# A change to a kernel

A Trainium2 kernel in raw Bass for eight cores. Each change is traced through the code before it is run; then its result is given, and at the end why.

## The inputs

From the reference program:

~~~python
kernel_name = 'mk_seq_preln_d1_jaxref_1024_d74f6b'
def setup_inputs(seed: int = 0):
    np.random.seed(seed)
    _w = jnp.asarray
    def _L0_attn_setup():
        import math
        import jax, jax.numpy as jnp
        import numpy as np
        HEADS = 16
        REL_WINDOW = 128
        key = jax.random.key(seed)
        k1, k2, k3, k4, k5 = jax.random.split(key, 5)
        b, s, d = (2, 2048, 1024)
        hd = d // HEADS
        R = 2 * REL_WINDOW + 1
        return {'x': jax.random.normal(k1, (b, s, d), dtype=jnp.float32), 'Wqkv': jax.random.normal(k2, (3 * d, d), dtype=jnp.float32) * (1.0 / math.sqrt(d)), 'bqkv': jax.random.normal(k3, (3 * d,), dtype=jnp.float32) * 0.02, 'Wr': jax.random.normal(k4, (R, hd), dtype=jnp.float32) * (1.0 / math.sqrt(hd)), 'br': jax.random.normal(k5, (R,), dtype=jnp.float32) * 0.02}
    _L0_attn_in = _L0_attn_setup()
    def _L0_ffn_setup():
        import jax, jax.numpy as jnp
        import numpy as np
        H_DIM, E_DIM = (1024, 512)
        N_SHARED, N_ROUTED, TOP_K = (2, 16, 4)
        B, S = (4, 2048)
        key = jax.random.key(seed)
        ks = jax.random.split(key, 6)
        sc = 1.0 / np.sqrt(H_DIM)
        ec = 1.0 / np.sqrt(E_DIM)
        return {'x': jax.random.normal(ks[0], (B, S, H_DIM), dtype=jnp.float32), 'shared_up': jax.random.uniform(ks[1], (N_SHARED, E_DIM, H_DIM), jnp.float32, -sc, sc), 'shared_down': jax.random.uniform(ks[2], (N_SHARED, H_DIM, E_DIM), jnp.float32, -ec, ec), 'routed_up': jax.random.uniform(ks[3], (N_ROUTED, E_DIM, H_DIM), jnp.float32, -sc, sc), 'routed_down': jax.random.uniform(ks[4], (N_ROUTED, H_DIM, E_DIM), jnp.float32, -ec, ec), 'router_w': jax.random.uniform(ks[5], (N_ROUTED, H_DIM), jnp.float32, -sc, sc)}
    _L0_ffn_in = _L0_ffn_setup()
    _d = {
        "L0_attn_x": _L0_attn_in["x"],
        "L0_attn_Wqkv": _L0_attn_in["Wqkv"],
        "L0_attn_bqkv": _L0_attn_in["bqkv"],
        "L0_attn_Wr": _L0_attn_in["Wr"],
        "L0_attn_br": _L0_attn_in["br"],
        "L0_ffn_shared_up": _L0_ffn_in["shared_up"],
        "L0_ffn_shared_down": _L0_ffn_in["shared_down"],
        "L0_ffn_routed_up": _L0_ffn_in["routed_up"],
        "L0_ffn_routed_down": _L0_ffn_in["routed_down"],
        "L0_ffn_router_w": _L0_ffn_in["router_w"],
    }
    _x0 = _d["L0_attn_x"]
    _d["L0_attn_x"] = jax.random.normal(jax.random.fold_in(jax.random.key(seed), 1), (4, 4096, 1024), dtype=_x0.dtype)
    del _x0
    return _d
~~~

## The kernel

This version passes the check below. Parts that the changes do not touch are left out, as marked.

~~~python
import contextlib
import numpy as np
import ml_dtypes
import concourse.bass as bass
import concourse.mybir as mybir
from concourse.bass_utils import run_bass_kernel_spmd
F32 = mybir.dt.float32
BF16 = mybir.dt.bfloat16
AF = mybir.ActivationFunctionType
ALU = mybir.AluOpType
AX = mybir.AxisListType
BF = ml_dtypes.bfloat16
H, HD, D, S, NQ = 16, 64, 1024, 4096, 2048
NKC, NQT, NE, ED = 32, 16, 18, 512
NG = 32
EPS = 1e-5
MSLACK = 24.0
VR, VL, VO, VB = 0, 1, 2, 3
def band_piece(kc, qt):
    p = (kc if kc != 31 else -1) - qt + 1
    return p if 0 <= p < 3 else None
BAND = (20, 22, 24, 26, 28, 30)
def kc_at(c):
    q4, i = 4 * (c // NKC % 4), c % NKC
    if i in BAND:
        return (q4 - 1 + BAND.index(i)) % NKC
    return (q4 + 5 + i - sum(b < i for b in BAND)) % NKC
def rp_step(g, j):
    return (2 if g == 0 else 22 if g == 1 else (g - 1) * NKC + 13) + 2 * j
def score_banks():
    qk, rp, had, k = {}, {}, [None] * 3, 0
    for c in range(NG * NKC):
        n = 3 if c < (NG - 1) * NKC else 2
        k = k % n
        qk[c] = (k, had[k])
        had[k] = ("exp", c)
        k += 1
        for g in (0, c // NKC + 1):
            for j in range(4):
                if g < NG and rp_step(g, j) == c:
# ... lines 41 to 45 left out
def up_at(th, e, i):
    if e < 2:
        return th * 144 + i // 4 * 8 + e * 4 + i % 4
    return th * 144 + e * 8 + i
def down_at(th, e, i):
    if e < 2:
        return th * 288 + i // 8 * 16 + e * 8 + i % 8
    return th * 288 + e * 16 + i
def q_spans(qblk, kc):
    out = []
    for j in range(4):
        qt = qblk * 4 + j
        if band_piece(kc, qt) is not None:
            v = VB
        elif kc >= 16:
            v = VO
        else:
            v = VR if kc > qt else VL
        if out and out[-1][2] == v:
            out[-1][1] = j + 1
# ... lines 66 to 68 left out
def build_program():
    nc = bass.Bass("TRN2", target_bir_lowering=False)
    es = contextlib.ExitStack()
    din = lambda n, s, dt=F32: nc.dram_tensor(n, s, dt, kind="ExternalInput")
    xT = din("xT", [D, S])
    wqT = din("wqT", [D, D]); wkT = din("wkT", [D, D]); wvT = din("wvT", [D, D])
    bq_i = din("bq", [128, 8]); bk_i = din("bk", [128, 8])
# ... lines 76 to 84 left out
    out_d = nc.dram_tensor("out", [D, NQ], F32, kind="ExternalOutput")
    k_hbm = nc.dram_tensor("k_hbm", [8, 128, S], BF16)
    q_hbm = nc.dram_tensor("q_hbm", [8, 128, NQ], BF16)
    v_hbm = nc.dram_tensor("v_hbm", [NKC, 128, D], BF16)
    e_hbm = nc.dram_tensor("e_hbm", [2, 64, NQ], BF16)
    gate_hbm = nc.dram_tensor("gate_hbm", [2, 16, 1024], BF16)
    rp_hbm = nc.dram_tensor("rp_hbm", [2, 8, 128, 512], BF16)
    sbt = lambda n, s, dt: es.enter_context(nc.sbuf_tensor(n, s, dt))
    x_own = sbt("x_own", [128, 16384], F32)
    big1 = sbt("big1", [128, 24576], BF16)
    f32s = sbt("f32s", [128, 8192], F32)
# ... lines 96 to 98 left out
    edgt = sbt("edgt", [128, 2048], F32)
    ones_bf = sbt("ones_bf", [128, 128], BF16)
    mean_bf = sbt("mean_bf", [128, 128], BF16)
    iden_bf = sbt("iden_bf", [128, 128], BF16)
# ... lines 103 to 110 left out
    wraug = sbt("wraug", [128, 512], BF16)
    scal = sbt("scal", [128, 32], F32)
    scb = sbt("scb", [128, 128], BF16)
    wrt_sb = sbt("wrt_sb", [128, 128], BF16)
    rowbf = sbt("rowbf", [128, 2048], BF16)
    X_B = bass.AP(x_own, 0, [[16384, 128], [1, 16384]]).bitcast(BF16)
    B1_F = bass.AP(big1, 0, [[24576, 128], [1, 24576]]).bitcast(F32)
    F32S_B = bass.AP(f32s, 0, [[8192, 128], [1, 8192]]).bitcast(BF16)
    wq, wk, wv = [X_B[:, i * 8192:(i + 1) * 8192] for i in range(3)]
    xslab = [x_own[:, 12288:16384], B1_F[:, 4096:8192]]
    xlnsl = [big3[:, 0:4096], big3[:, 4096:8192], big1[:, 0:4096]]
    T1 = f32c[:, 0:1024]
    BC1 = f32c[:, 1024:1536]
    BC2 = f32c[:, 1536:2048]
    sqn = f32c[0:64, 2048:4096]
    edg = edgt[0:64, :]
    kst = [bfc[:, i * 512:(i + 1) * 512] for i in range(4)]
    sqr = [bfc[:, 2048 + i * 512:2560 + i * 512] for i in range(4)]
    vstage = [F32S_B[:, 6144 + i * 1024:7168 + i * 1024] for i in range(2)]
    xsq = [F32S_B[:, 8192 + i * 512:8704 + i * 512] for i in range(2)]
    ebf = F32S_B[0:64, 8192:12288]
    kaug = [[big1[:, (b * 2 + hh) * 4096:(b * 2 + hh + 1) * 4096] for hh in range(2)]
            for b in range(2)]
    qaug = [[big1[:, 16384 + (b * 2 + hh) * 2048:16384 + (b * 2 + hh + 1) * 2048]
             for hh in range(2)] for b in range(2)]
    vaug = [F32S_B[:, b * 6144:(b + 1) * 6144] for b in range(2)]
    rpsb = F32S_B[:, 12288:16384]
    pos = [big3[:, b * 3072:(b + 1) * 3072] for b in range(2)]
# ... lines 139 to 152 left out
    MX, SM = route[:, 512:520], route[:, 520:528]
# ... lines 154 to 158 left out
    SP = [es.enter_context(nc.psum_tensor("SP0", [128, 1024], F32)),
          es.enter_context(nc.psum_tensor("SP1", [128, 1024], F32))]
    OA = es.enter_context(nc.psum_tensor("OA", [128, 512], F32))
    OB = es.enter_context(nc.psum_tensor("OB", [128, 512], F32))
    SP.append(es.enter_context(nc.psum_tensor("SP2", [128, 1024], F32)))
    PP = [SP[2][:, 0:512], SP[2][:, 512:1024]]
    qk_bank, rp_bank, st_had = score_banks()
    OO = [OA, OB]
    VP = SP[0]
    UP = [SP[0][:, 0:512], SP[0][:, 512:1024]]
    DN = [SP[1][:, 0:512], SP[1][:, 512:1024], OA[:, :], OB[:, :]]
    NRM = SP[1][0:64, 0:512]
    EDP = SP[1][0:64, 512:1024]
    def sems(names):
        return [es.enter_context(nc.semaphore(n)) for n in names.split()]
    d_const, d_w, d_wk, d_wq, d_wv, d_br, d_xo, d_e = sems(
        "d_const d_w d_wk d_wq d_wv d_br d_xo d_e")
    d_x = sems("d_x0 d_x1")
    d_vst = sems("d_vst0 d_vst1")
    d_kst = sems("d_kst0 d_kst1 d_kst2 d_kst3")
    v_rows0, t_bc0, v_bc0, v_wr2, v_mx, s_sq0, p_ones = sems(
        "v_rows0 t_bc0 v_bc0 v_wr2 v_mx s_sq0 p_ones")
    s_cast, s_sq, t_sq, v_st, v_var, s_rs, v_xln = sems(
        "s_cast s_sq t_sq v_st v_var s_rs v_xln")
    t_pr, s_pr, t_v, v_v, v_sqp, t_nrm, v_nk, s_nq, v_ed, v_km, s_km, v_e = sems(
        "t_pr s_pr t_v v_v v_sqp t_nrm v_nk s_nq v_ed v_km s_km v_e")
    d_k = sems("d_k0 d_k1")
    d_v = sems("d_v0 d_v1")
    d_q = sems("d_q0 d_q1")
    d_er = sems("d_er0 d_er1")
    d_pos = sems("d_pos0 d_pos1")
    d_rpw, t_rp, v_rp, v_patch = sems("d_rpw t_rp v_rp v_patch")
    t_qk, s_exp, t_pv, t_oa, v_oa, v_ob, v_epf = sems("t_qk s_exp t_pv t_oa v_oa v_ob v_epf")
    d_wrt, d_gst, d_out = sems("d_wrt d_gst d_out")
    d_gb = sems("d_gb0 d_gb1")
    d_wu = sems("d_wu0 d_wu1")
    d_wd = sems("d_wd0 d_wd1")
    v_c2, v_q2, s_c2, s_q2, t_s2, v_st2, v_var2, s_rs2, v_x2 = sems(
        "v_c2 v_q2 s_c2 s_q2 t_s2 v_st2 v_var2 s_rs2 v_x2")
    t_lg, v_lg, s_ex, v_g, t_gt, v_gt = sems("t_lg v_lg s_ex v_g t_gt v_gt")
    t_u, s_u, v_ac, t_d, v_d = sems("t_u s_u v_ac t_d v_d")
    pr_base = [16 * s if s < 4 else 64 + 8 * (s - 4) for s in range(9)]
    def sync_x(E, s_i):
        E.dma_start(out=xslab[s_i % 2].rearrange("p (c q) -> p c q", c=8),
                    in_=bass.AP(xT, s_i * 512, [[S, 128], [128 * S, 8], [1, 512]])
                    ).then_inc(d_x[s_i % 2], 16)
    def sync_q_rows(E, g):
        b, ch, q0 = g % 2, g // 4, (g % 4) * 512
        for hh in range(2):
            E.dma_start(out=qaug[b][hh][0:64, :].rearrange("p (v q) -> p v q", v=4),
                        in_=bass.AP(q_hbm, (ch * 128 + hh * 64) * NQ + q0,
                                    [[NQ, 64], [0, 4], [1, 512]])).then_inc(d_q[b], 16)
    def sync_e_store(E, blk):
        E.wait_ge(v_e, blk + 1)
        E.dma_start(out=bass.AP(e_hbm, blk * 512, [[NQ, 64], [64 * NQ, 2], [1, 512]]),
                    in_=ebf.rearrange("p (n q) -> p n q", n=2)[:, :, blk * 512:(blk + 1) * 512]
                    ).then_inc(d_e, 16)
    def sync_e_rows(E, g):
        b, ch, q0 = g % 2, g // 4, (g % 4) * 512
        E.wait_ge(d_e, 16 * min(g + 1, 4))
        for hh in range(2):
            E.dma_start(out=qaug[b][hh][64:66, :].rearrange("p (v q) -> p v q", v=4),
                        in_=bass.AP(e_hbm, (ch * 2 + hh) * NQ + q0,
                                    [[64 * NQ, 2], [16 * NQ, 4], [1, 512]])
                        ).then_inc(d_er[b], 16)
    def sync_pos(E, g):
        b = g % 2
        E.wait_ge(v_rp, 8 * (g + 1))
        E.dma_start(out=bass.AP(rp_hbm, b * 8 * 128 * 512,
                                [[512, 128], [128 * 512, 8], [1, 512]]),
                    in_=rpsb.rearrange("p (n r) -> p n r", n=8)).then_inc(d_rpw, 16)
        E.wait_ge(d_rpw, 16 * (g + 1))
        E.dma_start(out=pos[b].rearrange("p (n k) -> p n k", n=8),
                    in_=bass.AP(rp_hbm, b * 8 * 128 * 512 + 128,
                                [[511, 128], [128 * 512, 8], [1, 384]])
                    ).then_inc(d_pos[b], 16)
    def sync_gates(E, th):
        E.wait_ge(v_gt, 2 * (th + 1))
        E.dma_start(out=gate_hbm.ap()[th], in_=gateT[th]).then_inc(d_gst, 16)
        E.wait_ge(d_gst, 16 * (th + 1))
        for r_i in range(th * 16, th * 16 + 16):
            if r_i >= 2:
                E.wait_ge(v_ac, 8 * (r_i - 1))
            E.dma_start(out=gbc[r_i % 2], in_=bass.AP(gate_hbm, r_i * 1024, [[0, 128], [1, 1024]])
                        ).then_inc(d_gb[r_i % 2], 16)
    def sync_program(E):
        sync_x(E, 0)
        for dst, s in ((iden_bf[:, :], iden_i.ap()), (iota_sb[:, :], iota_i.ap()),
                       (nbr[:, :], nbr_i.ap()),
                       (hsel[:, :].rearrange("p (f c) -> p f c", f=8), hsel_i.ap()),
                       (bq_sb[:, :], bq_i.ap()), (bk8_sb[:, :], bk_i.ap()),
                       (f32c[0:1, 2048:3072], bv_row.ap()),
                       (bedge[0:64, :], bedge_i.ap()),
                       (f32c[0:1, 3072:3584], brpad_i.ap())):
            E.dma_start(out=dst, in_=s).then_inc(d_const, 16)
        sync_x(E, 1)
        E.wait_ge(v_rows0, 1)
        E.dma_start(out=wraug[66:67, :], in_=rowbf[0:1, 1024:1536]).then_inc(d_br, 16)
        E.dma_start(out=wraug[67:68, :], in_=rowbf[0:1, 1536:2048]).then_inc(d_br, 16)
        E.wait_ge(v_xln, 1)
        sync_x(E, 2)
        for s_i in range(8):
            for j in range(pr_base[s_i + 1] - pr_base[s_i]):
                g = pr_base[s_i] + j
                hbm = k_hbm if j < 8 else q_hbm
                E.wait_ge(s_pr, g + 1)
                E.dma_start(out=hbm.ap()[j % 8, :, s_i * 512:(s_i + 1) * 512],
                            in_=kst[g % 4]).then_inc(d_kst[g % 4], 16)
            if s_i == 1:
                E.wait_ge(d_kst[0], 16 * 3)
                E.wait_ge(p_ones, 1)
                sync_q_rows(E, 0)
            for tc in range(4):
                kc = s_i * 4 + tc
                if s_i == 7 and tc == 2:
                    sync_e_store(E, 0)
                E.wait_ge(v_v, 2 * kc + 2)
                E.dma_start(out=v_hbm.ap()[kc], in_=vstage[kc % 2]).then_inc(d_vst[kc % 2], 16)
                if tc == 2 and s_i + 3 < 8:
                    E.wait_ge(v_xln, s_i + 2)
                    sync_x(E, s_i + 3)
                if s_i == 7 and tc == 2:
                    sync_e_rows(E, 0)
        E.wait_ge(d_kst[0], 16 * 7)
        sync_q_rows(E, 1)
        sync_e_store(E, 1)
        E.wait_ge(t_v, 64)
        for c in range(8):
            E.dma_start(out=x_own[:, c * 2048:(c + 1) * 2048],
                        in_=xT.ap()[c * 128:(c + 1) * 128, 0:2048]).then_inc(d_xo, 16)
        sync_e_rows(E, 1)
        sync_pos(E, 0)
        sync_e_store(E, 2)
        sync_e_store(E, 3)
        sync_pos(E, 1)
        for i in range(4):
            E.wait_ge(d_kst[i], 16 * 24)
        for g in range(1, NG - 1):
            E.wait_ge(t_qk, NKC * g)
            sync_q_rows(E, g + 1)
            sync_e_rows(E, g + 1)
            sync_pos(E, g + 1)
        for th in range(2):
            if th == 0:
                sync_gates(E, 0)
            for i in range(16):
                c, jp = i // 2, i % 2
                q0 = th * 1024 + jp * 512
                E.wait_ge(v_d, down_at(th, NE - 1, i) + 1)
                E.dma_start(out=out_d.ap()[c * 128:(c + 1) * 128, q0:q0 + 512],
                            in_=x_own[:, c * 2048 + q0:c * 2048 + q0 + 512]).then_inc(d_out, 16)
            if th == 0:
                sync_gates(E, 1)
        E.wait_ge(d_out, 16 * 32)
    def gpsimd_k_load(E, ch):
        for hh in range(2):
            E.dma_start(out=kaug[ch % 2][hh][0:64, :],
                        in_=k_hbm.ap()[ch, hh * 64:(hh + 1) * 64, :]).then_inc(d_k[ch % 2], 16)
    def gpsimd_v_load(E, ch, lo, hi):
        va = vaug[ch % 2].rearrange("p (k c) -> p k c", c=192)
        for hh in range(2):
            E.dma_start(out=va[:, lo:hi, hh * 128:hh * 128 + 64],
                        in_=bass.AP(v_hbm, lo * 128 * D + ch * 128 + hh * 64,
                                    [[D, 128], [128 * D, hi - lo], [1, 64]])
                        ).then_inc(d_v[ch % 2], 16)
    def gpsimd_program(E):
        E.dma_start(out=wraug[0:64, :], in_=wrpadT.ap()).then_inc(d_w, 16)
        E.dma_start(out=wedge[:, :].rearrange("p (f c) -> p f c", f=8),
                    in_=wedge_i.ap()).then_inc(d_w, 16)
        E.dma_start(out=wrt_sb[:, :].rearrange("p (c r) -> p c r", c=8),
                    in_=bass.AP(wrtT, 0, [[16, 128], [128 * 16, 8], [1, 16]])).then_inc(d_wrt, 16)
        for dst, src, sem in ((wk, wkT, d_wk), (wq, wqT, d_wq), (wv, wvT, d_wv)):
            for c in range(8):
                E.dma_start(out=dst[:, c * 1024:(c + 1) * 1024],
                            in_=src.ap()[c * 128:(c + 1) * 128, :]).then_inc(sem, 16)
        E.memset(big1[64:68, 16384:24576], 1.0)
        E.drain()
        E.memset(vaug[0].rearrange("p (k c) -> p k c", c=192)[:, :, 64:128], 1.0)
        E.drain().then_inc(p_ones, 1)
        E.wait_ge(t_v, 48)
        E.memset(big1[64:66, 0:8192], 1.0)
        E.drain().then_inc(p_ones, 1)
        E.wait_ge(v_xln, 8)
        E.memset(big1[64:66, 8192:16384], 1.0)
        E.drain().then_inc(p_ones, 1)
        E.wait_ge(d_vst[0], 16 * 14)
        E.wait_ge(d_vst[1], 16 * 14)
        gpsimd_v_load(E, 0, 0, 28)
        E.wait_ge(d_kst[0], 16 * 23)
        gpsimd_k_load(E, 0)
        E.wait_ge(d_vst[0], 16 * 16)
        E.wait_ge(d_vst[1], 16 * 16)
        gpsimd_v_load(E, 0, 28, 32)
        for i in range(4):
            E.wait_ge(d_kst[i], 16 * 24)
        E.wait_ge(d_e, 64)
        E.memset(vaug[1].rearrange("p (k c) -> p k c", c=192)[:, :, 64:128], 1.0)
        E.drain().then_inc(p_ones, 1)
        for ch in range(1, 8):
            if ch >= 2:
                E.wait_ge(t_pv, 4 * NKC * (ch - 1))
            gpsimd_k_load(E, ch)
            gpsimd_v_load(E, ch, 0, 32)
        for th in range(2):
            for e in range(NE):
                n = th * NE + e
                if n == 0:
                    E.wait_ge(t_pv, 28 * NKC)
                elif n == 1:
                    E.wait_ge(d_rpw, 16 * NG)
                    E.wait_ge(v_patch, 16)
                else:
                    E.wait_ge(t_u, up_at((n - 2) // NE, (n - 2) % NE, 7) + 1)
                E.dma_start(out=wup[e % 2].rearrange("p (c q) -> p c q", c=8),
                            in_=bass.AP(wupT, e * D * ED, [[ED, 128], [128 * ED, 8], [1, ED]])
                            ).then_inc(d_wu[e % 2], 16)
                if n == 0:
                    E.wait_ge(t_qk, 31 * NKC)
                elif n == 1:
                    E.wait_ge(t_pv, NG * NKC)
                else:
                    E.wait_ge(t_d, down_at((n - 2) // NE, (n - 2) % NE, 15) + 1)
                E.dma_start(out=wdn[e % 2].rearrange("p (c q) -> p c q", c=4),
                            in_=bass.AP(wdnT, e * D * ED, [[D, 128], [128 * D, 4], [1, D]])
                            ).then_inc(d_wd[e % 2], 16)
    def mm(E, dst, lhsT, rhs, start, stop):
        return E.matmul(dst, lhsT, rhs, start=start, stop=stop, skip_group_check=True)
# ... lines 386 to 402 left out
    def tensor_stats(E, s_i, c):
        n = s_i * 8 + c
        if c == 0 and s_i:
            E.wait_ge(v_st, s_i)
        E.wait_ge(s_cast, n + 1)
        mm(E, OA[:, :], mean_bf[:, :], xlnsl[s_i % 3][:, c * 512:(c + 1) * 512], c == 0, c == 7)
        E.wait_ge(s_sq, n + 1)
        mm(E, OB[:, :], mean_bf[:, :], xsq[c % 2], c == 0, c == 7).then_inc(t_sq, 1)
    def tensor_bank(E, had):
        if had is not None and had[0] == "exp":
            E.wait_ge(s_exp, had[1] + 1)
        elif had is not None:
            E.wait_ge(v_rp, had[1] * 8 + had[2] * 2 + 2)
    def tensor_rp(E, g, jr):
        k, had = rp_bank[g, jr]
        tensor_bank(E, had)
        for r in (2 * jr, 2 * jr + 1):
            j = r % 4
            mm(E, SP[k][:, r % 2 * 512:r % 2 * 512 + 257],
               qaug[g % 2][r // 4][0:68, VB * 512 + j * 128:VB * 512 + (j + 1) * 128],
               wraug[0:68, 128:385], True, True).then_inc(t_rp, 1)
    def tensor_qk(E, c):
        g, kc = c // NKC, kc_at(c)
        b, qblk = g % 2, g % 4
        spans = q_spans(qblk, kc)
        k, had = qk_bank[c]
        tensor_bank(E, had)
        for hh in range(2):
            k_t = kaug[(g // 4) % 2][hh][0:66, kc * 128:(kc + 1) * 128]
            bank = SP[k][:, hh * 512:(hh + 1) * 512]
            for lo, hi, v in spans:
                r = mm(E, bank[:, lo * 128:hi * 128], k_t,
                       qaug[b][hh][0:66, v * 512 + lo * 128:v * 512 + hi * 128],
                       True, v != VB)
                if v == VB:
                    for j in range(lo, hi):
                        col = (hh * 4 + j) * 384 + band_piece(kc, qblk * 4 + j) * 128
                        r = mm(E, bank[:, j * 128:(j + 1) * 128], pos[b][:, col:col + 128],
                               iden_bf[:, :], False, j == hi - 1)
        r.then_inc(t_qk, 1)
    def tensor_pv(E, c):
        g, i, kc = c // NKC, c % NKC, kc_at(c)
        E.wait_ge(s_exp, c + 1)
        va = vaug[(g // 4) % 2]
        if c % (4 * NKC) == 0:
            p = c // (4 * NKC)
            E.wait_ge(d_v[p % 2], 32 * (p // 2 + 1) + (32 if p % 2 == 0 else 0))
        for hh in range(2):
            if i == 0 and g:
                E.wait_ge(v_oa if hh == 0 else v_ob, g)
            r = mm(E, OO[hh][:, :], va[:, kc * 192 + hh * 64:kc * 192 + hh * 64 + 128],
                   pch[c % 4][:, hh * 512:(hh + 1) * 512], i == 0, i == NKC - 1)
            if hh == 0 and i == NKC - 1:
                r.then_inc(t_oa, 1)
        r.then_inc(t_pv, 1)
    def tensor_stats2(E, blk, c):
        n = blk * 8 + c
        E.wait_ge(v_c2 if blk < 2 else s_c2, n % 16 + 1)
        mm(E, PP[0], mean_bf[:, :],
           xln2[blk // 2][:, c * 1024 + blk % 2 * 512:c * 1024 + blk % 2 * 512 + 512],
           c == 0, c == 7)
        E.wait_ge(v_q2 if blk < 2 else s_q2, n % 16 + 1)
        mm(E, PP[1], mean_bf[:, :], xsqe[c % 4], c == 0, c == 7).then_inc(t_s2, 1)
    def tensor_logits(E, th):
        for tc in range(8):
            for dc in range(8):
                r = mm(E, PP[0][:, tc * 16:(tc + 1) * 16],
                       xln2[th][:, dc * 1024 + tc * 128:dc * 1024 + (tc + 1) * 128],
                       wrt_sb[:, dc * 16:(dc + 1) * 16], dc == 0, dc == 7)
        r.then_inc(t_lg, 1)
    def tensor_gates(E, th):
        E.wait_ge(v_g, th + 1)
        for tc in range(8):
            r = mm(E, PP[tc // 4][0:16, tc % 4 * 128:(tc % 4 + 1) * 128],
                   scb[:, tc * 16:(tc + 1) * 16], iden_bf[:, :], True, True)
        r.then_inc(t_gt, 1)
    def tensor_up(E, th, e, i):
        ec, jp = (i % 4, i // 4) if e < 2 else (i // 2, i % 2)
        n, u = th * NE + e, up_at(th, e, i)
        if i == 0:
            E.wait_ge(d_wu[e % 2], 16 * (n // 2 + 1))
        if u >= 2:
            E.wait_ge(s_u, u - 1)
        for dc in range(8):
            r = mm(E, UP[u % 2], wup[e % 2][:, dc * 512 + ec * 128:dc * 512 + (ec + 1) * 128],
                   xln2[th][:, dc * 1024 + jp * 512:dc * 1024 + (jp + 1) * 512],
                   dc == 0, dc == 7)
        r.then_inc(t_u, 1)
# ... lines 491 to 509 left out
    def tensor_program(E):
        E.wait_ge(v_rows0, 1)
        for jp in range(2):
            mm(E, VP[:, jp * 512:(jp + 1) * 512], ones_bf[0:1, :],
               rowbf[0:1, jp * 512:(jp + 1) * 512], True, True)
        mm(E, PP[0][0:64, :], ones_bf[0:1, 0:64], rowbf[0:1, 1024:1536], True, True)
        E.wait_ge(v_wr2, 1)
        mm(E, PP[1][0:64, :], ones_bf[0:64, 0:64], sqr[0][0:64, :],
           True, True).then_inc(t_bc0, 1)
        E.wait_ge(v_bc0, 1)
        for c in range(8):
            tensor_stats(E, 0, c)
        for s_i in range(8):
# ... lines 523 to 527 left out
            for u in range(n_g + 8):
# ... lines 529 to 541 left out
                else:
# ... lines 543 to 549 left out
                    for dc in range(8):
                        r = mm(E, VP[:, jp * 512:(jp + 1) * 512],
                               x_s[:, dc * 512 + tc * 128:dc * 512 + (tc + 1) * 128],
                               wv[:, dc * 1024 + jp * 512:dc * 1024 + (jp + 1) * 512],
                               dc == 0, dc == 7)
                    r.then_inc(t_v, 1)
                    if h and s_i + 2 < 8:
                        tensor_stats(E, s_i + 2, h - 1)
# ... lines 558 to 566 left out
        E.wait_ge(d_br, 32)
        for c in range(NG * NKC):
            g, i, kc = c // NKC, c % NKC, kc_at(c)
            qblk, ch = g % 4, g // 4
            if i == 0:
                E.wait_ge(d_q[g % 2], 32 * (g // 2 + 1))
                E.wait_ge(d_er[g % 2], 32 * (g // 2 + 1))
                if qblk == 0:
                    E.wait_ge(p_ones, 2 if ch == 0 else 4)
                    E.wait_ge(d_k[ch % 2], 32 * (ch // 2 + 1))
            if i == BAND[0]:
                E.wait_ge(d_pos[g % 2], 16 * (g // 2 + 1))
            if qblk == 0 and kc == 31:
                E.wait_ge(v_patch, 2 * ch + 1)
            if qblk == 3 and kc == 16:
                E.wait_ge(v_patch, 2 * ch + 2)
            tensor_qk(E, c)
            for gr in (0, g + 1):
# ... lines 585 to 598 left out
            if c >= 3 and not (g and i == 3):
                if g and i == 4:
                    tensor_pv(E, c - 4)
                tensor_pv(E, c - 3)
        for c in range(NG * NKC - 3, NG * NKC):
            tensor_pv(E, c)
        for th in range(2):
# ... lines 606 to 651 left out
    def vector_rp(E, g):
        for r in range(8):
            n = g * 8 + r
            E.wait_ge(t_rp, n + 1)
            if r == 0 and g:
                E.wait_ge(d_rpw, 16 * g)
            lg = SP[rp_bank[g, r // 2][0]][:, r % 2 * 512:r % 2 * 512 + 257]
            E.tensor_copy(rpsb[:, r * 512 + 128:r * 512 + 385], lg)
            E.tensor_copy(rpsb[:, r * 512:r * 512 + 128], lg[:, 0:1].to_broadcast([128, 128]))
            E.tensor_copy(rpsb[:, r * 512 + 385:(r + 1) * 512],
                          lg[:, 256:257].to_broadcast([128, 127]))
            E.drain().then_inc(v_rp, 1)
    def vector_patch(E, g):
        if g % 4 in (0, 3):
            j, p, ecol, col = (0, 0, 384, 0) if g % 4 == 0 else (3, 2, 128, 1)
            E.drain()
            for hh in range(2):
                E.tensor_copy(scal[:, 24 + hh:25 + hh],
                              rpsb[:, (hh * 4 + j) * 512 + ecol:(hh * 4 + j) * 512 + ecol + 1])
            E.drain()
            E.wait_ge(d_pos[g % 2], 16 * (g // 2 + 1))
            for hh in range(2):
                at = (hh * 4 + j) * 384 + p * 128
                E.tensor_scalar(ptmp, pos[g % 2][:, at:at + 128], scal[:, 24 + hh:25 + hh],
                                nbr[:, col:col + 1], ALU.subtract, ALU.mult)
                E.drain()
                E.tensor_scalar(pos[g % 2][:, at:at + 128], ptmp, scal[:, 24 + hh:25 + hh],
                                None, ALU.add)
                E.drain()
            E.drain().then_inc(v_patch, 1)
    def vector_ln(E, s_i, k):
        b = s_i % 2
        if k == 0:
            E.wait_ge(t_sq, (s_i + 1) * 8)
            E.tensor_copy(BC1, OA[:, :])
            E.drain()
            E.tensor_mul(BC2, BC1, BC1)
            E.drain()
        elif k == 1:
            E.tensor_sub(BC2, OB[:, :], BC2)
            E.drain().then_inc(v_st, 1)
            E.tensor_scalar(BC2, BC2, 1.0, EPS, ALU.mult, ALU.add)
            E.drain()
        elif k == 2:
            E.reciprocal(BC2[:, 0:256], BC2[:, 0:256])
        elif k == 3:
            E.reciprocal(BC2[:, 256:512], BC2[:, 256:512])
            E.drain().then_inc(v_var, 1)
        else:
            c = (k - 4) // 2 * 2
            t3 = T1.rearrange("p (c q) -> p c q", c=2)
            if k % 2 == 0:
                E.tensor_sub(t3, xslab[b][:, c * 512:(c + 2) * 512].rearrange(
                    "p (c q) -> p c q", c=2), BC1.unsqueeze(1).to_broadcast([128, 2, 512]))
                E.drain()
            else:
                if k == 5:
                    E.wait_ge(s_rs, s_i + 1)
                E.tensor_mul(xlnsl[s_i % 3][:, c * 512:(c + 2) * 512].rearrange(
                    "p (c q) -> p c q", c=2), t3, BC2.unsqueeze(1).to_broadcast([128, 2, 512]))
                E.drain()
                if k == 11:
                    E.drain().then_inc(v_xln, 1)
    def vector_bias_rows(E, blk):
        lo, hi = blk * 512, (blk + 1) * 512
        ET = f32c[0:64, lo:hi]
        E.tensor_scalar(ET, sqn[:, lo:hi], scal[0:64, 18:19], scal[0:64, 5:6], ALU.mult, ALU.add)
        E.drain()
        E.tensor_sub(ET, edg[:, lo:hi], ET)
        E.drain()
        E.tensor_copy(ebf[:, lo:hi], ET)
        E.drain()
        E.tensor_sub(ebf[:, 2048 + lo:2048 + hi], ET, ebf[:, lo:hi])
        E.drain().then_inc(v_e, 1)
    def vector_finish(E, g):
        E.reciprocal(rec[0:64, :], osb[0][64:128, :])
        E.reciprocal(rec[64:128, :], osb[1][0:64, :])
        E.drain()
        E.tensor_mul(onm[0:64, :], osb[0][0:64, :], rec[0:64, :])
        E.tensor_mul(onm[64:128, :], osb[1][64:128, :], rec[64:128, :])
        E.drain()
        if g == 0:
            E.wait_ge(d_xo, 8 * 16)
        dst = x_own[:, (g // 4) * 2048 + (g % 4) * 512:(g // 4) * 2048 + (g % 4) * 512 + 512]
        E.tensor_add(dst, dst, onm)
        E.drain().then_inc(v_epf, 1)
    def vector_out(E, g):
        E.wait_ge(t_oa, g + 1)
        E.tensor_copy(osb[0], OA[:, :]).then_inc(v_oa, 1)
        E.wait_ge(t_pv, NKC * (g + 1))
        E.tensor_copy(osb[1], OB[:, :]).then_inc(v_ob, 1)
        E.drain()
    def vector_cast2(E, blk, lo, hi):
        for c in range(lo, hi):
            n = blk * 8 + c
            x_c = x_own[:, c * 2048 + blk * 512:c * 2048 + (blk + 1) * 512]
            E.tensor_copy(xln2[0][:, c * 1024 + blk * 512:c * 1024 + (blk + 1) * 512],
                          x_c).then_inc(v_c2, 1)
            if n >= 4:
                E.wait_ge(t_s2, n - 3)
            E.tensor_mul(xsqe[c % 4], x_c, x_c).then_inc(v_q2, 1)
    def vector_ln2(E, blk, k):
        if k == 0:
# ... lines 755 to 758 left out
            E.drain()
        elif k == 1:
            E.tensor_sub(BC2e[blk], PP[1], BC2e[blk])
            E.drain().then_inc(v_st2, 1)
            E.tensor_scalar(BC2e[blk], BC2e[blk], 1.0, EPS, ALU.mult, ALU.add)
            E.drain()
        elif k == 2:
            E.reciprocal(BC2e[blk][:, 0:256], BC2e[blk][:, 0:256])
        elif k == 3:
            E.reciprocal(BC2e[blk][:, 256:512], BC2e[blk][:, 256:512])
            E.drain().then_inc(v_var2, 1)
        else:
            c = (k - 4) // 2 * 2
            t3 = T1e.rearrange("p (c q) -> p c q", c=2)
            x3 = x_own[:, :].rearrange("p (c q) -> p c q", c=8)
            o3 = xln2[blk // 2].rearrange("p (c q) -> p c q", c=8)
            if k % 2 == 0:
# ... lines 776 to 786 left out
    def vector_route(E, th, k):
        wide = lambda a: a.unsqueeze(2).to_broadcast([128, 8, 16])
        if k == 0:
# ... lines 790 to 794 left out
            E.drain().then_inc(v_lg, 1)
        elif k == 1:
            E.wait_ge(s_ex, th + 1)
            E.reduce_sum(SM, W1, axis=AX.X)
# ... lines 799 to 805 left out
            E.drain()
        elif k < 6:
            E.reduce_max(MX, W0, axis=AX.X)
            E.drain()
            E.tensor_tensor(W2, W0, wide(MX), ALU.is_ge)
            E.drain()
            E.tensor_scalar(W2, W2, 1e30, -1e30, ALU.mult, ALU.add)
            E.drain()
            E.tensor_sub(W2, W2, iota_sb[:, :].unsqueeze(1).to_broadcast([128, 8, 16]))
# ... lines 815 to 819 left out
            E.tensor_add(KEEP, KEEP, W2)
            E.scalar_tensor_tensor(W0, W2, -1e30, W0, ALU.mult, ALU.add)
            E.drain()
        else:
# ... lines 824 to 827 left out
    def vector_gateT(E, th):
        E.wait_ge(t_gt, th + 1)
        for jp in range(2):
            E.tensor_copy(gateT[th][:, jp * 512:(jp + 1) * 512],
                          PP[jp][0:16, :]).then_inc(v_gt, 1)
    def vector_act(E, th, e, i):
        ec, jp = i // 2, i % 2
        n, r_i = th * NE + e, th * 16 + e - 2
        if i == 0:
            E.wait_ge(d_gb[r_i % 2], 16 * (r_i // 2 + 1))
            if n >= 2:
                E.wait_ge(t_d, down_at((n - 2) // NE, (n - 2) % NE, 15) + 1)
        E.wait_ge(s_u, up_at(th, e, i) + 1)
        E.tensor_mul(act[e % 2][:, ec * 1024 + jp * 512:ec * 1024 + (jp + 1) * 512],
                     gel[(r_i * 8 + i) % 4], gbc[r_i % 2][:, jp * 512:(jp + 1) * 512]
                     ).then_inc(v_ac, 1)
    def vector_down(E, th, e, i):
        hc, jp = (i % 8, i // 8) if e < 2 else (i // 2, i % 2)
        d = down_at(th, e, i)
        at = hc * 2048 + th * 1024 + jp * 512
        E.wait_ge(t_d, d + 1)
        E.tensor_add(x_own[:, at:at + 512], x_own[:, at:at + 512], DN[d % 4]).then_inc(v_d, 1)
    def vector_program(E):
        E.wait_ge(d_const, 9 * 16)
        E.memset(ones_bf[:, :], 1.0)
        E.memset(mean_bf[:, :], 1.0 / 1024)
        E.memset(wraug[64:68, :], 0.0)
        E.tensor_scalar(bk8_sb[:, :], bk8_sb[:, :], 0.125, None, ALU.mult)
        E.tensor_copy(rowbf[0:1, 0:1024], f32c[0:1, 2048:3072])
        E.tensor_copy(rowbf[0:1, 1024:1536], f32c[0:1, 3072:3584])
# ... lines 858 to 865 left out
        E.tensor_copy(f32c[0:64, 0:512], PP[0][0:64, :])
        E.reduce_max(scal[0:64, 0:1], PP[1][0:64, 128:385], axis=AX.X)
        E.drain().then_inc(v_mx, 1)
        E.tensor_scalar(f32c[0:64, 512:1024], f32c[0:64, 0:512], -1.0, None, ALU.mult)
        E.drain()
        E.tensor_max(f32c[0:64, 512:1024], f32c[0:64, 512:1024], f32c[0:64, 0:512])
        E.drain()
        E.reduce_max(scal[0:64, 3:4], f32c[0:64, 640:897], axis=AX.X)
        E.drain()
        E.tensor_scalar(scal[0:64, 5:6], scal[0:64, 3:4], -MSLACK, None, ALU.add)
        E.drain().then_inc(v_bc0, 1)
        for k in range(12):
            vector_ln(E, 0, k)
        for s_i in range(8):
            n_g = pr_base[s_i + 1] - pr_base[s_i]
            for u in range(n_g + 8):
                if u == 11:
                    E.wait_ge(t_nrm, pr_base[s_i] + 8)
                    E.reduce_max(scal[0:64, 8 + s_i:9 + s_i], NRM, axis=AX.X
                                 ).then_inc(v_nk, 1)
                    if s_i == 7:
                        E.drain()
                        E.reduce_max(scal[0:64, 16:17], scal[0:64, 8:16], axis=AX.X)
                        E.drain().then_inc(v_km, 1)
                        E.wait_ge(s_km, 1)
                        E.tensor_add(scal[0:64, 18:19], scal[0:64, 17:18], scal[0:64, 2:3])
                        E.drain()
                        E.wait_ge(s_nq, 4)
                        vector_bias_rows(E, 0)
                if u == 19 and n_g == 16:
                    E.wait_ge(t_nrm, pr_base[s_i] + 16)
                    E.tensor_scalar(edg[:, s_i * 512:(s_i + 1) * 512], EDP, bedge[0:64, 0:1],
                                    None, ALU.add).then_inc(v_ed, 1)
                if u < n_g:
                    g = pr_base[s_i] + u
                    E.wait_ge(s_pr, g + 1)
                    if g >= 4:
                        E.wait_ge(t_nrm, g - 3)
                    E.tensor_mul(sqr[g % 4], kst[g % 4], kst[g % 4]).then_inc(v_sqp, 1)
                else:
                    h = u - n_g
                    kc, jp = s_i * 4 + h // 2, h % 2
                    E.wait_ge(t_v, s_i * 8 + h + 1)
                    if kc >= 2:
                        E.wait_ge(d_vst[kc % 2], 16 * (kc // 2))
                    E.tensor_add(vstage[kc % 2][:, jp * 512:(jp + 1) * 512],
                                 VP[:, jp * 512:(jp + 1) * 512],
                                 bVbc[:, jp * 512:(jp + 1) * 512]).then_inc(v_v, 1)
                k = u - 9 if s_i == 0 else u
                if s_i + 1 < 8 and 0 <= k < 12:
                    vector_ln(E, s_i + 1, k)
        vector_bias_rows(E, 1)
        vector_rp(E, 0)
        vector_bias_rows(E, 2)
        vector_bias_rows(E, 3)
        for g in range(NG - 2):
            if g == 0:
                vector_patch(E, 0)
            vector_rp(E, g + 1)
            vector_patch(E, g + 1)
            vector_out(E, g)
            vector_finish(E, g)
        vector_rp(E, NG - 1)
        E.wait_ge(t_qk, 28 * NKC)
        vector_cast2(E, 0, 0, 4)
        vector_out(E, NG - 2)
        vector_cast2(E, 0, 4, 8)
        for k in range(4):
            vector_ln2(E, 0, k)
# ... lines 935 to 979 left out
    def scalar_stats(E, s_i, c):
        n = s_i * 8 + c
        if c == 0:
            E.wait_ge(d_x[s_i % 2], 16 * (s_i // 2 + 1))
            if s_i >= 3:
                E.wait_ge(t_v, 8 * (s_i - 2))
        x_c = xslab[s_i % 2][:, c * 512:(c + 1) * 512]
        E.copy(xlnsl[s_i % 3][:, c * 512:(c + 1) * 512], x_c).then_inc(s_cast, 1)
        if n >= 2:
            E.wait_ge(t_sq, n - 1)
        E.square(xsq[c % 2], x_c).then_inc(s_sq, 1)
    def scalar_rstd(E, s_i):
        E.wait_ge(v_var, s_i + 1)
        E.sqrt(BC2, BC2).then_inc(s_rs, 1)
    def scalar_cast2(E, blk):
        for c in range(8):
            n = blk * 8 + c
            x_c = x_own[:, c * 2048 + blk * 512:c * 2048 + (blk + 1) * 512]
            E.copy(xln2[1][:, c * 1024 + blk % 2 * 512:c * 1024 + blk % 2 * 512 + 512],
                   x_c).then_inc(s_c2, 1)
            E.wait_ge(t_s2, n - 3)
            E.square(xsqe[c % 4], x_c).then_inc(s_q2, 1)
    def scalar_rstd2(E, blk):
        E.wait_ge(v_var2, blk + 1)
        E.sqrt(BC2e[blk], BC2e[blk]).then_inc(s_rs2, 1)
    def scalar_route(E, th):
        E.wait_ge(v_lg, th + 1)
        E.activation(W1, W0, AF.Exp).then_inc(s_ex, 1)
    def scalar_gelu(E, th, e, i):
        ec, jp = (i % 4, i // 4) if e < 2 else (i // 2, i % 2)
# ... lines 1010 to 1021 left out
    def scalar_program(E):
        E.wait_ge(v_mx, 1)
        E.sqrt(scal[0:64, 2:3], scal[0:64, 0:1]).then_inc(s_sq0, 1)
        E.wait_ge(d_const, 9 * 16)
        for c in range(8):
            scalar_stats(E, 0, c)
        scalar_rstd(E, 0)
        for s_i in range(8):
# ... lines 1030 to 1036 left out
                if s_i == 0 and j == 14:
                    scalar_rstd(E, 1)
                if 0 < s_i < 7 and j == 5:
                    scalar_rstd(E, s_i + 1)
                E.wait_ge(t_pr, g + 1)
                if g >= 4:
                    E.wait_ge(d_kst[g % 4], 16 * (g // 4))
                    E.wait_ge(t_nrm, g - 3)
                if g == 0:
                    E.wait_ge(v_rows0, 1)
                E.activation(kst[g % 4], PP[g % 2][:, :], AF.Identity, bias=bias[:, fc:fc + 1],
                             scale=0.125 if j < 8 else 1.0).then_inc(s_pr, 1)
            for c in range(8):
                if s_i + 2 < 8:
                    scalar_stats(E, s_i + 2, c)
                if n_g == 16 and c == 4:
                    E.wait_ge(t_nrm, pr_base[s_i] + 16)
                    E.sqrt(sqn[:, s_i * 512:(s_i + 1) * 512], NRM).then_inc(s_nq, 1)
        E.wait_ge(v_km, 1)
        E.sqrt(scal[0:64, 17:18], scal[0:64, 16:17]).then_inc(s_km, 1)
        for c in range(NG * NKC):
            E.wait_ge(t_qk, c + 1)
            if c >= 4:
                E.wait_ge(t_pv, c - 3)
            E.activation(pch[c % 4], SP[qk_bank[c][0]][:, :], AF.Exp).then_inc(s_exp, 1)
            if c == (NG - 1) * NKC + 17:
                scalar_rstd2(E, 0)
        scalar_rstd2(E, 1)
        for th in range(2):
            for i in range(4):
                scalar_gelu(E, th, 0, i)
            for i in range(4):
                scalar_gelu(E, th, 1, i)
            if th == 0:
                scalar_route(E, 0)
            for e in range(2):
                for i in range(4, 8):
                    scalar_gelu(E, th, e, i)
            for e in range(2, NE):
                if th == 0 and e in (7, 11):
                    scalar_rstd2(E, 2 if e == 7 else 3)
# ... lines 1078 to 1091 left out
_CACHE = {}
def _prep_core_inputs(inputs, c):
# ... lines 1094 to 1096 left out
    if key not in _CACHE:
        Wqkv = np.asarray(inputs["L0_attn_Wqkv"]).reshape(16, 3, 64, 1024)
        WQ = Wqkv[:, 0].reshape(1024, 1024)
        WK = Wqkv[:, 1].reshape(1024, 1024)
        WV = Wqkv[:, 2].reshape(1024, 1024)
# ... lines 1102 to 1148 left out
    d = {k: v for k, v in shared.items() if k not in ("WrT", "br")}
    d.update(xT=xTc, wedge=wedge, bedge=bedge, nbr=nbr)
    return d
_NC = None
def kernel(**inputs):
    global _NC
    in_maps = [_prep_core_inputs(inputs, c) for c in range(8)]
    if _NC is None:
        _NC = build_program()
# ... lines 1158 to 1166 left out
~~~

## The check

Each version is built for the chip and then run in the instruction-level simulator with its race detector on. The run must end, and the outputs must be finite and agree with the reference within bounds. A version can fail by a data race, a semaphore race, a deadlock, NaN or inf, wrong values, a read of memory that it has not written, or a refusal by the build. The simulator fills memory that was never written with NaN and refuses most reads of bytes that still belong to an earlier tile.

## Change 1, to the kernel above

~~~diff
--- before.py
+++ after.py
@@ -184,6 +184,7 @@
         "t_pr s_pr t_v v_v v_sqp t_nrm v_nk s_nq v_ed v_km s_km v_e")
     d_k = sems("d_k0 d_k1")
     d_v = sems("d_v0 d_v1")
+    d_va = sems("d_va0 d_va1 d_va2")
     d_q = sems("d_q0 d_q1")
     d_er = sems("d_er0 d_er1")
     d_pos = sems("d_pos0 d_pos1")
@@ -232,6 +233,11 @@
                     in_=bass.AP(rp_hbm, b * 8 * 128 * 512 + 128,
                                 [[511, 128], [128 * 512, 8], [1, 384]])
                     ).then_inc(d_pos[b], 16)
+    def sync_x_own(E, c):
+        if c:
+            E.wait_ge(d_xo, 16 * c)
+        E.dma_start(out=x_own[:, c * 2048:(c + 1) * 2048],
+                    in_=xT.ap()[c * 128:(c + 1) * 128, 0:2048]).then_inc(d_xo, 16)
     def sync_gates(E, th):
         E.wait_ge(v_gt, 2 * (th + 1))
         E.dma_start(out=gate_hbm.ap()[th], in_=gateT[th]).then_inc(d_gst, 16)
@@ -282,12 +288,10 @@
         E.wait_ge(d_kst[0], 16 * 7)
         sync_q_rows(E, 1)
         sync_e_store(E, 1)
-        E.wait_ge(t_v, 64)
-        for c in range(8):
-            E.dma_start(out=x_own[:, c * 2048:(c + 1) * 2048],
-                        in_=xT.ap()[c * 128:(c + 1) * 128, 0:2048]).then_inc(d_xo, 16)
         sync_e_rows(E, 1)
         sync_pos(E, 0)
+        E.wait_ge(t_v, 64)
+        sync_x_own(E, 0)
         sync_e_store(E, 2)
         sync_e_store(E, 3)
         sync_pos(E, 1)
@@ -297,6 +301,8 @@
             E.wait_ge(t_qk, NKC * g)
             sync_q_rows(E, g + 1)
             sync_e_rows(E, g + 1)
+            if g % 4 == 2 and g < 28:
+                sync_x_own(E, g // 4 + 1)
             sync_pos(E, g + 1)
         for th in range(2):
             if th == 0:
@@ -314,13 +320,13 @@
         for hh in range(2):
             E.dma_start(out=kaug[ch % 2][hh][0:64, :],
                         in_=k_hbm.ap()[ch, hh * 64:(hh + 1) * 64, :]).then_inc(d_k[ch % 2], 16)
-    def gpsimd_v_load(E, ch, lo, hi):
+    def gpsimd_v_load(E, ch, lo, hi, sem):
         va = vaug[ch % 2].rearrange("p (k c) -> p k c", c=192)
         for hh in range(2):
             E.dma_start(out=va[:, lo:hi, hh * 128:hh * 128 + 64],
                         in_=bass.AP(v_hbm, lo * 128 * D + ch * 128 + hh * 64,
                                     [[D, 128], [128 * D, hi - lo], [1, 64]])
-                        ).then_inc(d_v[ch % 2], 16)
+                        ).then_inc(sem, 16)
     def gpsimd_program(E):
         E.dma_start(out=wraug[0:64, :], in_=wrpadT.ap()).then_inc(d_w, 16)
         E.dma_start(out=wedge[:, :].rearrange("p (f c) -> p f c", f=8),
@@ -335,6 +341,9 @@
         E.drain()
         E.memset(vaug[0].rearrange("p (k c) -> p k c", c=192)[:, :, 64:128], 1.0)
         E.drain().then_inc(p_ones, 1)
+        E.wait_ge(d_vst[0], 16 * 8)
+        E.wait_ge(d_vst[1], 16 * 8)
+        gpsimd_v_load(E, 0, 0, 16, d_va[0])
         E.wait_ge(t_v, 48)
         E.memset(big1[64:66, 0:8192], 1.0)
         E.drain().then_inc(p_ones, 1)
@@ -343,12 +352,12 @@
         E.drain().then_inc(p_ones, 1)
         E.wait_ge(d_vst[0], 16 * 14)
         E.wait_ge(d_vst[1], 16 * 14)
-        gpsimd_v_load(E, 0, 0, 28)
+        gpsimd_v_load(E, 0, 16, 28, d_va[1])
         E.wait_ge(d_kst[0], 16 * 23)
         gpsimd_k_load(E, 0)
         E.wait_ge(d_vst[0], 16 * 16)
         E.wait_ge(d_vst[1], 16 * 16)
-        gpsimd_v_load(E, 0, 28, 32)
+        gpsimd_v_load(E, 0, 28, 32, d_va[2])
         for i in range(4):
             E.wait_ge(d_kst[i], 16 * 24)
         E.wait_ge(d_e, 64)
@@ -358,7 +367,7 @@
             if ch >= 2:
                 E.wait_ge(t_pv, 4 * NKC * (ch - 1))
             gpsimd_k_load(E, ch)
-            gpsimd_v_load(E, ch, 0, 32)
+            gpsimd_v_load(E, ch, 0, 32, d_v[ch % 2])
         for th in range(2):
             for e in range(NE):
                 n = th * NE + e
@@ -443,10 +452,12 @@
     def tensor_pv(E, c):
         g, i, kc = c // NKC, c % NKC, kc_at(c)
         E.wait_ge(s_exp, c + 1)
-        va = vaug[(g // 4) % 2]
-        if c % (4 * NKC) == 0:
-            p = c // (4 * NKC)
-            E.wait_ge(d_v[p % 2], 32 * (p // 2 + 1) + (32 if p % 2 == 0 else 0))
+        ch = g // 4
+        va = vaug[ch % 2]
+        if c < NKC and kc in (5, 16, 31):
+            E.wait_ge(d_va[(5, 16, 31).index(kc)], 32)
+        if c % (4 * NKC) == 0 and ch:
+            E.wait_ge(d_v[ch % 2], 32 * ((ch + 1) // 2))
         for hh in range(2):
             if i == 0 and g:
                 E.wait_ge(v_oa if hh == 0 else v_ob, g)
@@ -712,17 +723,23 @@
                 E.drain()
                 if k == 11:
                     E.drain().then_inc(v_xln, 1)
-    def vector_bias_rows(E, blk):
+    def vector_bias_rows(E, blk, steps=range(4)):
         lo, hi = blk * 512, (blk + 1) * 512
         ET = f32c[0:64, lo:hi]
-        E.tensor_scalar(ET, sqn[:, lo:hi], scal[0:64, 18:19], scal[0:64, 5:6], ALU.mult, ALU.add)
-        E.drain()
-        E.tensor_sub(ET, edg[:, lo:hi], ET)
-        E.drain()
-        E.tensor_copy(ebf[:, lo:hi], ET)
-        E.drain()
-        E.tensor_sub(ebf[:, 2048 + lo:2048 + hi], ET, ebf[:, lo:hi])
-        E.drain().then_inc(v_e, 1)
+        for k in steps:
+            if k == 0:
+                E.tensor_scalar(ET, sqn[:, lo:hi], scal[0:64, 18:19], scal[0:64, 5:6],
+                                ALU.mult, ALU.add)
+                E.drain()
+            elif k == 1:
+                E.tensor_sub(ET, edg[:, lo:hi], ET)
+                E.drain()
+            elif k == 2:
+                E.tensor_copy(ebf[:, lo:hi], ET)
+                E.drain()
+            else:
+                E.tensor_sub(ebf[:, 2048 + lo:2048 + hi], ET, ebf[:, lo:hi])
+                E.drain().then_inc(v_e, 1)
     def vector_finish(E, g):
         E.reciprocal(rec[0:64, :], osb[0][64:128, :])
         E.reciprocal(rec[64:128, :], osb[1][0:64, :])
@@ -730,8 +747,8 @@
         E.tensor_mul(onm[0:64, :], osb[0][0:64, :], rec[0:64, :])
         E.tensor_mul(onm[64:128, :], osb[1][64:128, :], rec[64:128, :])
         E.drain()
-        if g == 0:
-            E.wait_ge(d_xo, 8 * 16)
+        if g % 4 == 0:
+            E.wait_ge(d_xo, 16 * (g // 4 + 1))
         dst = x_own[:, (g // 4) * 2048 + (g % 4) * 512:(g // 4) * 2048 + (g % 4) * 512 + 512]
         E.tensor_add(dst, dst, onm)
         E.drain().then_inc(v_epf, 1)
@@ -891,7 +908,6 @@
                         E.tensor_add(scal[0:64, 18:19], scal[0:64, 17:18], scal[0:64, 2:3])
                         E.drain()
                         E.wait_ge(s_nq, 4)
-                        vector_bias_rows(E, 0)
                 if u == 19 and n_g == 16:
                     E.wait_ge(t_nrm, pr_base[s_i] + 16)
                     E.tensor_scalar(edg[:, s_i * 512:(s_i + 1) * 512], EDP, bedge[0:64, 0:1],
@@ -911,6 +927,8 @@
                     E.tensor_add(vstage[kc % 2][:, jp * 512:(jp + 1) * 512],
                                  VP[:, jp * 512:(jp + 1) * 512],
                                  bVbc[:, jp * 512:(jp + 1) * 512]).then_inc(v_v, 1)
+                if s_i == 7 and 11 <= u < 15:
+                    vector_bias_rows(E, 0, [u - 11])
                 k = u - 9 if s_i == 0 else u
                 if s_i + 1 < 8 and 0 <= k < 12:
                     vector_ln(E, s_i + 1, k)
@@ -1054,6 +1072,7 @@
                     E.sqrt(sqn[:, s_i * 512:(s_i + 1) * 512], NRM).then_inc(s_nq, 1)
         E.wait_ge(v_km, 1)
         E.sqrt(scal[0:64, 17:18], scal[0:64, 16:17]).then_inc(s_km, 1)
+        E.activation(scal[0:1, 20:21], ones_bf[0:1, 0:1], AF.Exp)
         for c in range(NG * NKC):
             E.wait_ge(t_qk, c + 1)
             if c >= 4:
~~~

### Trace

1. The hunks, in order.
 - New semaphores `d_va0..2`.
 - `sync_x_own(E, c)`: one 2048-column chunk of `x_own`, semaphore `d_xo`.
 - `sync_program`: the eight `x_own` loads behind `t_v` 64 become chunk 0 after `sync_pos(E, 0)`, and chunks 1..7 inside the group loop.
 - `gpsimd_v_load` takes a semaphore. The load of `vaug[0]` is split 0..16, 16..28, 28..32 on `d_va[0..2]`, the first behind `d_vst` 16*8. Chapters 1..7 stay on `d_v[ch % 2]`.
 - `tensor_pv`: waits on `d_va` at kc 5, 16, 31 and a new `d_v` count.
 - `vector_bias_rows` gets `steps`; block 0 is spread over u = 11..14 of slab 7.
 - `vector_finish` waits for `d_xo` at each g % 4 == 0.
 - `scalar_program`: an extra Exp into `scal[0:1, 20:21]`.

2. `d_xo`: which chunks are issued, and can two be in flight? The guard `g % 4 == 2 and g < 28` over g = 1..30 fires at 2, 6, 10, 14, 18, 22, 26, giving c = 1..7. With chunk 0 that is eight. Each c > 0 first runs `E.wait_ge(d_xo, 16 * c)`, so only one load is outstanding, and a value of 16(c+1) means chunk c and nothing else. The DMA page of the Trainium skill warns that two DMAs in flight on one semaphore let a wait pass early; that cannot happen here.

3. Consumer: `vector_finish(g)` uses chunk g // 4 at columns (g//4)*2048 + (g%4)*512. At g = 0 it waits 16, at g = 4 it waits 32, at g = 28 it waits 128. Groups 1..3 use chunk 0, already waited for by the same engine. Later readers: `vector_cast2(E, 0, 0, 4)` follows the loop to g = 29, so `d_xo` 128 has been met. The lines that order `scalar_cast2` are left out; its blocks 2 and 3 need results of later finishes in any case.

4. Does a late chunk overwrite live bytes? Columns 0..12287 of `x_own` hold `wq`, `wk`, `wv`; 12288..16383 hold `xslab[0]`. The last V matmul gives `t_v` 64, and the sync engine still waits for that before chunk 0; later chunks follow in its program. Chunk 1 writes 2048..4095 while finishes 1..3 write inside 0..2047, so they are disjoint.

5. Deadlock through the moved load? Sync runs `sync_pos(0)` (needs `v_rp` 8), chunk 0, e stores 2 and 3, `sync_pos(1)` (needs `v_rp` 16). Vector runs rp(0), bias 2 and 3, patch(0), rp(1), patch(1), out(0), finish(0). The first vector need of `d_xo` comes after everything sync awaits ahead of chunk 0. In the middle, chunk 1 is issued at g = 2 after `t_qk` 64 and before `sync_pos(3)`; finish(4) comes after vector_rp(5), which is far later. For the last, chunk 7 is issued at sync g = 26 and finish(28) needs it. No cycle appears.

6. The removed position of `t_v` 64: did `sync_e_rows(1)` or `sync_pos(0)` rest on it? `sync_e_store(1)` waits for `v_e` 2, which vector gives only after its slab-7 loop, where it waited `t_v` up to 7*8+7+1 = 64. So `pos[0]` in `big3[:, 0:3072]`, over the old `xlnsl[0]`, is still written after every V matmul. `qaug[1]` lies at `big1` 20480 onward, outside `xlnsl[2]` and `xslab[1]`.

7. First V load. `d_vst[0] >= 128` and `d_vst[1] >= 128` mean stores of kc 0,2,..,14 and 1,3,..,15. Could kc 16's store fill in for kc 14's? Vector waits `d_vst[kc % 2]` 16*(kc//2) = 128 before writing stage 0 for kc 16, so kc 14 has landed first. HBM rows 0..15 are therefore complete. The destination is `vaug[0]` columns 0:64 and 128:192 of each 192; the ones memset covers 64:128 of all 32 kc and was drained at the start. A temporary sharing those bytes would already collide with that memset (the alias lines 139 to 152 are partly left out). `vstage` begins at 6144, where `vaug[0]` ends.

8. Does the new gpsimd wait block? It needs slab 3's stores, which do not depend on `p_ones` 2; the next wait, `t_v` 48, is later anyway. `p_ones` order stays 1, 2, 3, 4.

9. `d_va` in `tensor_pv`: for c < 32, `kc_at` yields 5..24 at i = 0..19, then 31 at 20, 25 at 21, 0 at 22, 26, 1, 27, 2, 28, 3, 29, 4, 30. The part 0..15 is first touched at kc 5, 16..27 at kc 16 (i = 11), 28..31 at kc 31 (i = 20). Each wait is for 32, the full total of two DMAs. kc 0..4 and 28 come after their waits on the same queue.

10. `d_v` counts: `d_v[0]` now gets only chapters 2, 4, 6, reaching 32, 64, 96; `32*((ch+1)//2)` gives 32, 64, 96. `d_v[1]` gets 1, 3, 5, 7, reaching 32..128; the formula gives 32, 64, 96, 128. Chapter ch's load waits `t_pv` 128*(ch-1), so loads on one semaphore do not overlap.

11. Spread bias rows: slab 7 has n_g = 8, so u goes 0..15 and steps 0..3 run at 11, 12, 13, 14. The u == 11 block first drains `scal` 18 and waits `s_nq` 4. Every step ends in a drain. Between them only `vstage` adds and sqr-free V work occur; `vector_ln`, which owns T1 over ET, does not run in slab 7. `ebf` overlaps `xsq`, already dead after `t_sq` 64.

12. Can `v_e` now come too late? Sync waits `v_e` 1 at tc = 2, before storing kc 30. Vector raises it at u = 14, h = 6, kc 31, after waiting `d_vst[1]` 16*15, i.e. store of kc 29, issued at tc = 1. At u = 12 and 13, kc 30 needs store 28, issued at tc = 0. Neither needs kc 30's store. The tensor side needs only `v_v` for VP as far as printed. The trip at u = 15 still uses kc 31's stage, so nothing blocks.

13. The added Exp: bf16 SBUF input, fp32 SBUF output, legal for ScalarE. `ones_bf` was set by vector long before `v_km`. Column 20 is used by no printed line (0, 2, 3, 5, 8..18, 24, 25 are); lines 858 to 865 are not shown. The value is unread, so it only brings the table load forward.

14. No suspicion survives. The riskiest new access is the early `vaug[0]` load from `v_hbm`, closed by `E.wait_ge(d_vst[0], 16 * 8)` with its partner and vector's own reuse wait. Close behind is bias rows against the kc 30 store, closed in step 12. The forecast is a pass, with the left-out lines the only doubt.

Verdict before the run: it passes the check (chance of passing: 90 in 100).

### Result

The version passed the check. It also gave the right result on a Trainium2 chip.

## Why change 1 passed

A near version failed with a data race:

~~~text
RaceCondition: Single-core race (core 0)
READ(f32s) without proper synchronization with prior op WRITE(f32s) that updates d_va2 to 16, but this READ only waited on d_va2 >= 0. The prior op is SDMA packets on SWDGE queue 0 (qPoolDynamic) engines 0,1,2,3,4,5,6,7,8,9,10,11,12,13,14,15 (#33 on engine 0).
Prior Instruction I-862 :  PL DMACopy out=[dt.bfloat16@f32s_set+5376:[[16384, 128], [192, 4], [1, 64]]] in=[dt.bfloat16@v_hbm_set+3670016:[[1024, 128], [131072, 4], [1, 64]]] queue=qPoolDynamic mode=Copy oob_is_err=True cce_op=AluOpType.bypass single_packet=False ant_dge_precooked=False  update:S[d_va2]+=16
[cut]
~~~

From that version to this one:

~~~diff
--- before.py
+++ after.py
@@ -455,6 +455,6 @@
         ch = g // 4
         va = vaug[ch % 2]
-        if c < NKC and kc in (5, 16, 28):
-            E.wait_ge(d_va[(5, 16, 28).index(kc)], 32)
+        if c < NKC and kc in (5, 16, 31):
+            E.wait_ge(d_va[(5, 16, 31).index(kc)], 32)
         if c % (4 * NKC) == 0 and ch:
             E.wait_ge(d_v[ch % 2], 32 * ((ch + 1) // 2))
~~~

The place easiest to break is the third load, `gpsimd_v_load(E, 0, 28, 32, d_va[2])`. Group 0 does not visit key chunks in ascending order. `kc_at` gives 5 to 24 at i = 0 to 19, then 31 at i = 20, because `BAND[0]` is 20 and (0 - 1 + 0) % 32 = 31. Chunk 28 comes only at i = 27. So the first use of the range 28..31 is chunk 31, and `kc in (5, 16, 31)` puts the full count of 32 there, ahead of 28, 29 and 30 on the same queue.

The near version waits at 28. Its message fits: the writing DMA starts at `f32s_set+5376`, and 5376 / 192 = 28, four chunks long. The source 3670016 is 28 * 128 * 1024. It is the hh = 0 half, which takes `d_va2` to 16. The reader "only waited on d_va2 >= 0". The message as cut does not name the reader. The near version's wait at 28 stands ahead of chunks 28, 29 and 30, so the one printed read of this range left without it is the `tensor_pv` matmul for chunk 31 at i = 20.

The deciding rule comes from the code and the message: the wait must stand before the first read in visiting order. That a DMA has landed only at its full count is stated by the Trainium skill's page on DMA.

The trace in hindsight. The forecast was right. Step 9 decided it: it lists the visiting order with "31 at 20" ahead of chunk 28 and finds each `d_va` wait at the first touch with 32, the total of two DMAs. Recounted: `d_xo` chunks at g = 2 to 26 by fours, seven; `d_v` totals 96 and 128; `d_vst[1]` 16*15 before chunk 31's stage.

Left-out lines carried parts of step 3 (order of `scalar_cast2`), step 7 (other users of the `vaug[0]` bytes), step 12 (tensor side) and step 13 (other users of column 20). Step 7's appeal to the ones memset is a guess, since that memset covers only columns 64:128. The pass settles these doubts for the simulator; the chip run gave the right result.

To carry over. When one load is split into parts with a semaphore each, list the consumer's real visiting order and check that each part's wait stands before the first index that falls in it, which need not be the part's lowest.
